# A change to a kernel

A Trainium2 kernel in raw Bass for eight cores. Each change is traced through the code before it is run; then its result is given, and at the end why.

## The inputs

The reference program's inputs, by name, type and shape, before any split over the cores:

~~~text
x: float32 [8, 112, 1024]
ctx_4096: float32 [8, 375, 1024]
L0_attn_W_in: float32 [4096, 1024]
L0_attn_conv_w: float32 [2048, 4]
L0_attn_conv_b: float32 [2048]
L0_attn_W_x: float32 [96, 2048]
L0_attn_W_dt: float32 [2048, 64]
L0_attn_b_dt: float32 [2048]
L0_attn_A_log: float32 [2048, 16]
L0_attn_D: float32 [2048]
L0_attn_W_out: float32 [1024, 2048]
L0_ffn_router_weight: float32 [64, 1024]
L0_ffn_router_bias: float32 [64]
L0_ffn_expert_bias: float32 [64, 1024]
~~~

## The kernel

This version passes the check below.

~~~python
import concourse.bass as bass
from concourse import mybir
from contextlib import ExitStack
F32 = mybir.dt.float32
ALU = mybir.AluOpType
ACT = mybir.ActivationFunctionType
AX = mybir.AxisListType
NCORES = 8
L, H = 112, 1024
DI, NS, R, KC = 2048, 16, 64, 4
SK, E = 375, 64
P = 128
NI, NK = DI // P, H // P
HALF = H // 2
SSM = R + 2 * NS
SC = SK // 3
LN_EPS, RMS_EPS = 1e-5, 1e-6
LOG_EXP = "natural_log_exp_and_others"
GT = 4
NG = NI // GT
ST = 2
NU = 4
SUBS = NI // ST
UPS = NS // NU
UNITS = SUBS * UPS
UPG = UNITS // NG
W = GT * L
RUNS = NU * ST
LAST = UNITS - UPS
GROUPS = SUBS + 1
LAG = 2
DECAYS, DRIVES, STATES = 2, 3, 4
SLOTS = 11
USES = [("x", t) for t in range(NI)] + [("gate", t) for t in range(NI)] + [("out", t) for t in range(NI)]
USE = {what: n for n, what in enumerate(USES)}
CONTEXT_AT = 2 * NI
PIECES = [[(0, 2), (2, 4), (4, 6), (6, 8)], [(0, 4), (4, 8)], [(0, 4), (4, 6), (6, 8)]]
BEFORE = [sum(len(p) for p in PIECES[:k]) for k in range(len(PIECES))]
QUARTER = H // 4
MEAN, VAR, LOGV, RSTD = range(24, 28)
TAKEN = -3.4028234663852886e38
WARM = 5
DT_PARTS = [(0, 2), (2, 4), (4, 8), (8, 12), (12, 16)]
BC_AT = 20
GATE_TILES = {2: [4], 3: [5], 5: [6, 7], 6: [8], 8: [9], 9: [10], 10: [11], 12: [12], 13: [13], 14: [14], 15: [15]}
DT_PE = {0: 1, 3: 2, 8: 3, 13: 4}
OUT_TILES = {17: [0], 18: [1, 2], 19: [3], 21: [4], 22: [5], 23: [6], 25: [7, 8], 26: [9], 27: [10], 29: [11], 31: [12]}
BACK_PE = {5.5: 0, 9.5: 1, 13.5: 2, 18: 3, 22: 4, 25.5: 5, 29.5: 6}
LATE_SUMS = [6, 10, 14, 15, 18, 19, 22, 26, 27, 31]
SOFT_ACT = {0.5: 1, 3.5: 2, 8.5: 3, 13.5: 4}
LOG_ACT = {1: 1, 5.5: 2, 9.5: 3, 15: 4}
GATE_ACT = {1.5: 0, 7: 1, 11.5: 2, 16: 3}
ROWS_ACT = {6: 0, 9.5: 1, 13.5: 2, 17: 3, 21.5: 4, 25.5: 5, 29: 6}
POOL_DRIVES = {1: 3, **{UPS * s: UPS * s + UPS - 1 for s in range(1, SUBS)}}
BY_POOL = sorted(POOL_DRIVES.values())
POOL_PAIRS = sorted({q // UPS for q in BY_POOL})
KMEAN_ACT = {19.5: 0, 20.5: 1, 23.5: 2}
STEP_DVE = {2.5: 1, 7: 2, 12.5: 3, 17: 4}
DRIVE_DVE = {3: 1, 7: 2, 15: 3, 22: 4}
GATE_DVE = {3: 0, 8: 1, 13: 2, 17.5: 3}
GATED_DVE = {7: 0, 11.5: 1, 15: 2, 19: 3, 23: 4, 27: 5, 30.5: 6}
CONST = {"conv_w": (0, NI * KC), "conv_b": (NI * KC, NI), "a_log": (NI * (KC + 1), NI * NS),
         "d_skip": (NI * (KC + 1 + NS), NI)}
NCONST = NI * (KC + 2 + NS)
def decoder_layer(nc, x, ctx, ctx_t, w_in, w_out, w_x, w_dt, consts, means, w_router, b_router, e_bias, out):
    bc_rows = nc.dram_tensor("bc_rows", (NS, 2 * L), F32, kind="Internal").ap()
    kmean_row = nc.dram_tensor("kmean_row", (SK,), F32, kind="Internal").ap()
    with ExitStack() as stack:
        def sb(name, shape):
            return stack.enter_context(nc.sbuf_tensor(name, shape, F32))
        def bank(name, banks=1):
            return stack.enter_context(nc.psum_tensor(name, [P, 512 * banks], F32))
        def sem(name):
            return stack.enter_context(nc.semaphore(name))
        rows = sb("rows", [L, H])
        xn = sb("xn", [L, H])
        xnT = sb("xnT", [P, NK, L])
        xs = sb("xs", [P, NI, L])
        xd = sb("xd", [P, NI, L])
        wr = sb("wr", [P, SLOTS, NK * P])
        wx = sb("wx", [P, NI, SSM])
        wdt = sb("wdt", [R + 1, DI])
        cst = sb("cst", [P, NCONST])
        a_neg = sb("a_neg", [P, NI, NS])
        mean_w = sb("mean_w", [SSM, SSM])
        ident = sb("ident", [P, P])
        ssm = sb("ssm", [SSM, L])
        ssm_sq = sb("ssm_sq", [SSM, L])
        ssm_rs = sb("ssm_rs", [SSM, 2, L])
        ts = sb("ts", [R + 1, L])
        bc = sb("bc", [SSM, L])
        bc_all = sb("bc_all", [P, NS, 2, L])
        b1 = sb("b1", [P, NU, L])
        soft = sb("soft", [P, 3, W])
        gate = sb("gate", [P, 3, W])
        sg = sb("sg", [P, NI, L])
        dt = sb("dt", [P, NI, L])
        u_pool = sb("u_pool", [P, 2, ST, L])
        drv = sb("drv", [P, DRIVES, RUNS, L])
        h = sb("h", [P, STATES, RUNS, L])
        y_t = sb("y_t", [L, 2, ST * P])
        v = sb("v", [P, NI, L])
        kT = sb("kT", [P, NK, SK])
        kv = sb("kv", [SC, 3, H])
        rw = sb("rw", [P, NK, E])
        rb = sb("rb", [P, E])
        eb = sb("eb", [E, H])
        ones = sb("ones", [P, 1])
        kmean = sb("kmean", [SC, 3])
        kmean_all = sb("kmean_all", [P, SK])
        logit = sb("logit", [L, E])
        eps = sb("eps", [P, 2])
        stats = sb("stats", [L, 3, 28])
        e_s = sb("e_s", [L, SK])
        eT = sb("eT", [SC, 3, L])
        sm = sb("sm", [L, 16])
        e_r = sb("e_r", [L, E])
        rest = sb("rest", [L, E])
        w_r = sb("w_r", [L, E])
        rT = sb("rT", [E, L])
        res = sb("res", [L, H])
        def const(name):
            at, n = CONST[name]
            return cst[:, at:at + n]
        cw = const("conv_w").rearrange("p (i k) -> p i k", i=NI)
        cb = const("conv_b")
        dsk = const("d_skip")
        D = [bank("decay0", 2), bank("decay1", 2)]
        U, YB = bank("u"), bank("y")
        M = [bank("shared0"), bank("shared1")]
        DA, DB = [d[:, 0:512] for d in D], [d[:, 512:1024] for d in D]
        decay = [d[:, 0:RUNS * L].rearrange("p (r t) -> p r t", r=RUNS) for d in D]
        u = U[:, 0:W].rearrange("p (j t) -> p j t", j=GT)
        Y = [YB[0:L, 0:ST * P]] * (SUBS - 1) + [YB[0:L, 0:P], DA[0][0:L, 0:P]]
        YT = [YB[:, ST * P:ST * (P + L)]] * (SUBS - 1) + [YB[:, ST * P:ST * P + L], DA[0][:, P:P + L]]
        OUT = M
        XB = [DA[0], DB[0], DA[1], DB[1]]
        XNT = [(M[0], M[1], U, YB), (DA[1], DB[1]), (DA[1], DB[1], YB)]
        SCORE, TURNED = DB[0], DA[0]
        ET = (DA[0], DA[1], DB[1])
        PV = (YB, U, M[0])
        MIX = (M[0], M[1], DA[1], DB[1])
        DT_BANK = (M[0], M[0], M[1], M[0], M[1])
        GATE_BANK = (M[1], M[0], M[1], M[0])
        x_in = [sem("x_in0"), sem("x_in1")]
        const_in, wx_in, wdt_in, mean_in = sem("const_in"), sem("wx_in"), sem("wdt_in"), sem("mean_in")
        w_in_sem = [sem(f"w_in{s}") for s in range(SLOTS)]
        kT_in, kv_in, rw_in, eb_in = sem("kT_in"), sem("kv_in"), sem("rw_in"), sem("eb_in")
        w_used = sem("w_used")
        setup = sem("setup")
        ones_ready = sem("ones_ready")
        decay_zero = sem("decay_zero")
        stat = sem("stat")
        mv_ready, lv_ready, rs_ready, xn_ready = sem("mv_ready"), sem("lv_ready"), sem("rs_ready"), sem("xn_ready")
        xT_full = sem("xT_full")
        xT_ready = sem("xT_ready")
        a_exp, a_ready = sem("a_exp"), sem("a_ready")
        conv_started, conv_step, x_silu = sem("conv_started"), sem("conv_step"), sem("x_silu")
        xd_ready = sem("xd_ready")
        ssm_full, ssm_copied, sq_ready, mean_full = sem("ssm_full"), sem("ssm_copied"), sem("sq_ready"), sem("mean_full")
        ms_log, ms_rs, ts_ready, bc_ready = sem("ms_log"), sem("ms_rs"), sem("ts_ready"), sem("bc_ready")
        b1_full, b1_copied = sem("b1_full"), sem("b1_copied")
        bc_full, bc_copied, bc_stored = sem("bc_full"), sem("bc_copied"), sem("bc_stored")
        bc_in = [sem(f"bc_in{c}") for c in range(1, UPS)]
        z_full, z_abs, z_exp, z_log = sem("z_full"), sem("z_abs"), sem("z_exp"), sem("z_log")
        dt_ready, u_ready = sem("dt_ready"), sem("u_ready")
        g_exp, g_log, g_sig, sg_ready = sem("g_exp"), sem("g_log"), sem("g_sig"), sem("sg_ready")
        pool_input, pool_drive = sem("pool_input"), sem("pool_drive")
        decay_ready, drive_done, scan_done, hc_done = sem("decay_ready"), sem("drive_done"), sem("scan_done"), sem("hc_done")
        summed, y_out, y_turned, v_ready = sem("summed"), sem("y_out"), sem("y_turned"), sem("v_ready")
        out_done = sem("out_done")
        x1_ready, s_full, max_ready, e_ready, rec_ready = (sem(n) for n in ("x1_ready", "s_full", "max_ready", "e_ready", "rec_ready"))
        eT_full, eT_ready, pv_full, x2_ready = (sem(n) for n in ("eT_full", "eT_ready", "pv_full", "x2_ready"))
        l_full, rmax_ready, er_ready, top = (sem(n) for n in ("l_full", "rmax_ready", "er_ready", "top"))
        wr_ready, wT_full, wT_ready, wsum_ready = (sem(n) for n in ("wr_ready", "wT_full", "wT_ready", "wsum_ready"))
        kmean_ready, kmean_stored, kmean_in = sem("kmean_ready"), sem("kmean_stored"), sem("kmean_in")
        kT_centred, wsum_full, rw_centred = sem("kT_centred"), sem("wsum_full"), sem("rw_centred")
        last_hc, l_ready, esum_ready = sem("last_hc"), sem("l_ready"), sem("esum_ready")
        mix_full, res_ready, stored = (sem(n) for n in ("mix_full", "res_ready", "stored"))
        x3_ready = [sem("x3_ready0"), sem("x3_ready1")]
        def dt_part(tile):
            return [first <= tile < end for first, end in DT_PARTS].index(True)
        def part_tiles(part):
            return slice(*DT_PARTS[part])
        def dt_columns(part):
            return (DT_PARTS[part][1] - DT_PARTS[part][0]) * L
        def drives(units):
            return units - len([q for q in BY_POOL if q < units])
        def run_of(q, r):
            if q < LAST:
                return ST * (q // UPS) + r % ST, NU * (q % UPS) + r // ST
            return NI - ST + (q - LAST) // 2, RUNS * ((q - LAST) % 2) + r
        def by_state(q, s):
            n0 = run_of(q, 0)[1]
            if q < LAST:
                return bc_all[:, n0:n0 + NU, s, :].unsqueeze(2).to_broadcast([P, NU, ST, L])
            return bc_all[:, n0:n0 + RUNS, s, :]
        def by_tile(q, pair):
            if q < LAST:
                return pair.unsqueeze(1).to_broadcast([P, NU, ST, L])
            i = run_of(q, 0)[0] % ST
            return pair[:, i:i + 1, :].to_broadcast([P, RUNS, L])
        def shaped(q, runs):
            return runs.rearrange("p (n i) t -> p n i t", i=ST) if q < LAST else runs
        def group(tile):
            return min(tile // ST, SUBS - 1) if tile < NI - 1 else SUBS
        def group_tiles(g):
            return slice(ST * g, ST * (g + 1)) if g < SUBS - 1 else slice(NI - GROUPS + g, NI - GROUPS + g + 1)
        def group_end(g):
            return UPS * (g + 1) if g < SUBS - 1 else UNITS - 2 * (GROUPS - 1 - g)
        def half(t, k):
            return t[:, k * HALF:(k + 1) * HALF]
        def quarter(t, k):
            return t[:, k * QUARTER:(k + 1) * QUARTER]
        block = stack.enter_context(nc.Block())
        @block.sync
        def _(sp):
            def load_tile(n):
                kind, t = USES[n]
                src = {"x": w_in[t], "gate": w_in[(NI + t) % (2 * NI)], "out": w_out[t % NI]}[kind]
                if n >= SLOTS:
                    sp.wait_ge(w_used, n - SLOTS + 1)
                sp.dma_start(wr[:, n % SLOTS, :], src).then_inc(w_in_sem[n % SLOTS], 16)
            for part in range(2):
                sp.dma_start(half(rows, part), half(x, part)).then_inc(x_in[part], 16)
            for n in range(len(USES)):
                load_tile(n)
                if n == NI - 1:
                    sp.dma_start(wx[:, :, :], w_x).then_inc(wx_in, 16)
                    sp.dma_start(wdt[:, :], w_dt).then_inc(wdt_in, 16)
                if n == BC_AT:
                    sp.wait_ge(bc_ready, 1)
                    sp.dma_start(bc_rows.rearrange("n (s t) -> (n s) t", s=2), bc[R:SSM, :]).then_inc(bc_stored, 16)
                    sp.wait_ge(bc_stored, 16)
                    for c in range(1, UPS):
                        part = bc_rows[c * NU:(c + 1) * NU, :].rearrange("n f -> (n f)")
                        sp.dma_start(bc_all[:, c * NU:(c + 1) * NU, :, :].rearrange("p n s t -> p (n s t)"),
                                     part.partition_broadcast(P)).then_inc(bc_in[c - 1], 16)
                if n == CONTEXT_AT:
                    sp.dma_start(kv[:, :, :], ctx.rearrange("(c p) n -> p c n", p=SC)).then_inc(kv_in, 16)
                    sp.dma_start(kT[:, :, :], ctx_t).then_inc(kT_in, 16)
                    sp.dma_start(rw[:, :, :], w_router).then_inc(rw_in, 16)
                    sp.dma_start(rb[:, :], b_router[0, :].partition_broadcast(P)).then_inc(rw_in, 16)
                    sp.dma_start(eb[:, :], e_bias).then_inc(eb_in, 16)
            sp.wait_ge(kmean_ready, 3)
            sp.dma_start(kmean_row.rearrange("(p c) -> p c", p=SC), kmean[:, :]).then_inc(kmean_stored, 16)
            sp.wait_ge(kmean_stored, 16)
            sp.dma_start(kmean_all[:, :], kmean_row.partition_broadcast(P)).then_inc(kmean_in, 16)
            sp.wait_ge(res_ready, 2)
            sp.dma_start(half(out, 0), half(res, 0)).then_inc(stored, 16)
            sp.wait_ge(res_ready, 4)
            sp.dma_start(quarter(out, 3), quarter(res, 3)).then_inc(stored, 16)
            sp.wait_ge(stored, 48)
        @block.gpsimd
        def _(pool):
            pool.memset(ident[:, :], 0.0).then_inc(setup, 1)
            pool.memset(eps[:, 0:1], LN_EPS)
            pool.memset(eps[:, 1:2], RMS_EPS).then_inc(setup, 1)
            pool.wait_ge(setup, 2)
            pool.affine_select(out=ident[:, :], in_=ident[:, :], compare_op=ALU.not_equal, fill=1.0, base=0,
                               pattern=[[-1, P]], channel_multiplier=1).then_inc(setup, 1)
            def skip(g):
                pool.wait_ge(x_silu, GT * (g + 1))
                tiles = slice(GT * g, GT * (g + 1))
                d = dsk[:, tiles].unsqueeze(2).to_broadcast([P, GT, L])
                pool.tensor_tensor(xd[:, tiles, :], xs[:, tiles, :], d, ALU.mult).then_inc(xd_ready, 1)
            pool.wait_ge(const_in, 16)
            for g in range(NG):
                skip(g)
            pool.wait_ge(xd_ready, NG)
            def pool_inputs(s):
                at = POOL_PAIRS.index(s)
                pool.wait_ge(dt_ready, dt_part(ST * s) + 1)
                if at >= 2:
                    pool.wait_ge(pool_drive, len([q for q in BY_POOL if q // UPS <= POOL_PAIRS[at - 2]]))
                tiles = slice(ST * s, ST * (s + 1))
                pool.tensor_tensor(u_pool[:, at % 2, :, :], dt[:, tiles, :], xs[:, tiles, :], ALU.mult).then_inc(pool_input, 1)
            def drive(q):
                at = POOL_PAIRS.index(q // UPS)
                if q < UPS:
                    pool.wait_ge(bc_in[q - 1], 16)
                pool.wait_ge(pool_input, at + 1)
                pool.wait_ge(scan_done, q - DRIVES + 1)
                pool.tensor_tensor(shaped(q, drv[:, q % DRIVES, :, :]), by_tile(q, u_pool[:, at % 2, :, :]),
                                   by_state(q, 0), ALU.mult).then_inc(pool_drive, 1)
            for q in range(UNITS - 1):
                if q in POOL_DRIVES and BY_POOL.index(POOL_DRIVES[q]) == len([d for d in BY_POOL if d // UPS < POOL_DRIVES[q] // UPS]):
                    pool_inputs(POOL_DRIVES[q] // UPS)
                if q == 0:
                    pool.wait_ge(bc_copied, 2)
                elif q < UPS:
                    pool.wait_ge(bc_in[q - 1], 16)
                pool.wait_ge(scan_done, q + 1)
                hc = shaped(q, h[:, q % STATES, :, :])
                pool.tensor_tensor(hc, hc, by_state(q, 1), ALU.mult).then_inc(hc_done, 1)
                if q in POOL_DRIVES:
                    drive(POOL_DRIVES[q])
            pool.wait_ge(kT_in, 16)
            pool.wait_ge(kmean_in, 16)
            for k in range(NK):
                keys = kT[:, k, :].rearrange("q (c p) -> q c p", p=SC)
                pool.tensor_tensor(keys, keys, kmean_all[:, :].rearrange("q (p c) -> q c p", p=SC), ALU.add).then_inc(kT_centred, 1)
        @block.scalar
        def _(act):
            def norm_scale(k):
                act.wait_ge(mv_ready, k + 1)
                act.activation(stats[:, k, LOGV:LOGV + 1], stats[:, k, VAR:VAR + 1], ACT.Ln, bias=eps[0:L, 0:1]).then_inc(lv_ready, 1)
                act.wait_ge(lv_ready, k + 1)
                act.activation(stats[:, k, RSTD:RSTD + 1], stats[:, k, LOGV:LOGV + 1], ACT.Exp, scale=-0.5).then_inc(rs_ready, 1)
            def norm_columns(k):
                for p, (a, b) in enumerate(PIECES[k]):
                    act.wait_ge(xT_full, BEFORE[k] + p + 1)
                    act.copy(xnT[:, a:b, :], XNT[k][p][:, 0:(b - a) * L]
                             .rearrange("p (k t) -> p k t", k=b - a)).then_inc(xT_ready, 1)
            act.preload_act_table_set(LOG_EXP)
            act.wait_ge(x_in[0], 16)
            act.dma_start(cst[:, :], consts).then_inc(const_in, 16)
            act.dma_start(mean_w[:, :], means).then_inc(mean_in, 16)
            act.wait_ge(setup, 3)
            norm_scale(0)
            norm_columns(0)
            act.wait_ge(const_in, 16)
            act.activation(a_neg[:, :, :].rearrange("p i n -> p (i n)"), const("a_log"), ACT.Exp).then_inc(a_exp, 1)
            def silu(i):
                act.wait_ge(conv_step, (KC - 1) * (i + 1))
                act.activation(xs[:, i, :], xs[:, i, :], ACT.Silu).then_inc(x_silu, 1)
            for i in range(NI):
                act.wait_ge(w_used, USE[("x", i)] + 1)
                act.activation(xs[:, i, :], XB[i % 4][:, 0:L], ACT.Identity, bias=cb[:, i:i + 1],
                               scale=cw[:, i, KC - 1:KC]).then_inc(conv_started, 1)
                if i:
                    silu(i - 1)
            silu(NI - 1)
            act.preload_act_table_set(LOG_EXP)
            act.wait_ge(ssm_full, 1)
            act.activation(ssm_sq[:, :], YB[0:SSM, 0:L], ACT.Square).then_inc(sq_ready, 1)
            act.copy(ssm[:, :], YB[0:SSM, 0:L]).then_inc(ssm_copied, 1)
            act.wait_ge(mean_full, 1)
            act.activation(ssm_rs[:, 0, :], M[0][0:SSM, 0:L], ACT.Ln, bias=eps[0:SSM, 1:2]).then_inc(ms_log, 1)
            act.wait_ge(ms_log, 1)
            act.activation(ssm_rs[:, 1, :], ssm_rs[:, 0, :], ACT.Exp, scale=-0.5).then_inc(ms_rs, 1)
            def soft_abs(p):
                act.wait_ge(z_full, p + 1)
                act.activation(soft[:, 0, 0:dt_columns(p)], DT_BANK[p][:, 0:dt_columns(p)], ACT.Abs).then_inc(z_abs, 1)
            def soft_exp(p):
                act.wait_ge(z_abs, p + 1)
                act.activation(soft[:, 1, 0:dt_columns(p)], soft[:, 0, 0:dt_columns(p)], ACT.Exp, scale=-1.0).then_inc(z_exp, 1)
            def soft_log(p):
                act.wait_ge(z_exp, p + 1)
                if p:
                    act.wait_ge(dt_ready, p)
                act.activation(soft[:, 2, 0:dt_columns(p)], soft[:, 1, 0:dt_columns(p)], ACT.Ln, bias=1.0).then_inc(z_log, 1)
            def gate_exp(g):
                act.wait_ge(w_used, USE[("gate", GT * g + GT - 1)] + 1)
                act.activation(gate[:, 0, :], GATE_BANK[g][:, 0:W], ACT.Exp, scale=-1.0).then_inc(g_exp, 1)
            def gate_log(g):
                act.wait_ge(g_exp, g + 1)
                act.activation(gate[:, 1, :], gate[:, 0, :], ACT.Ln, bias=1.0).then_inc(g_log, 1)
            def gate_sigmoid(g):
                act.wait_ge(g_log, g + 1)
                if g:
                    act.wait_ge(sg_ready, g)
                act.activation(gate[:, 2, :], gate[:, 1, :], ACT.Exp, scale=-1.0).then_inc(g_sig, 1)
            def bc_copy(s):
                act.wait_ge(bc_full, s + 1)
                act.copy(bc_all[:, 0:NU, s, :], YB[:, 0:NU * L].rearrange("p (n t) -> p n t", n=NU)).then_inc(bc_copied, 1)
            def decays(q, parts):
                for r in parts:
                    tile, n = run_of(q, r)
                    if r == 0:
                        act.wait_ge(dt_ready, dt_part(tile) + 1)
                        if q >= DECAYS:
                            act.wait_ge(scan_done, q - DECAYS + 1)
                    ins = act.activation(decay[q % DECAYS][:, r, 1:L], dt[:, tile, 1:L], ACT.Exp,
                                         scale=a_neg[:, tile, n:n + 1])
                    if r == RUNS - 1:
                        ins.then_inc(decay_ready, 1)
            def y_rows(g):
                act.wait_ge(summed, group_end(g))
                if g >= 2:
                    act.wait_ge(y_turned, g - 1)
                act.copy(y_t[:, g % 2, 0:Y[g].shape[1]], Y[g]).then_inc(y_out, 1)
            def context_mean(c):
                if c == 0:
                    act.wait_ge(kv_in, 16)
                    act.wait_ge(dt_ready, len(DT_PARTS))
                else:
                    act.wait_ge(kmean_ready, c)
                act.activation(soft[0:SC, :, :].rearrange("p s t -> p (s t)")[:, 0:H], kv[:, c, :], ACT.Identity,
                               scale=-1.0 / H, accum_out=kmean[:, c:c + 1]).then_inc(kmean_ready, 1)
            def beside(q):
                if q in ROWS_ACT:
                    y_rows(ROWS_ACT[q])
                if q in SOFT_ACT:
                    soft_abs(SOFT_ACT[q])
                    soft_exp(SOFT_ACT[q])
                if q in LOG_ACT:
                    soft_log(LOG_ACT[q])
                if q in GATE_ACT:
                    gate_exp(GATE_ACT[q])
                    gate_log(GATE_ACT[q])
                    gate_sigmoid(GATE_ACT[q])
                if q in KMEAN_ACT:
                    context_mean(KMEAN_ACT[q])
            soft_abs(0)
            soft_exp(0)
            soft_log(0)
            bc_copy(0)
            act.wait_ge(decay_zero, 1)
            act.wait_ge(a_ready, 1)
            decays(0, range(RUNS))
            bc_copy(1)
            act.wait_ge(decay_zero, 2)
            for q in range(UNITS):
                if q < UNITS - 1:
                    decays(q + 1, range(RUNS // 2))
                beside(q)
                if q < UNITS - 1:
                    decays(q + 1, range(RUNS // 2, RUNS))
                beside(q + 0.5)
            y_rows(GROUPS - 2)
            y_rows(GROUPS - 1)
            norm_columns(1)
            norm_scale(1)
            act.wait_ge(max_ready, 1)
            for n, (a, b) in enumerate(((0, SC), (SC, SK))):
                act.activation(e_s[:, a:b], SCORE[0:L, a:b], ACT.Exp, bias=sm[:, 0:1],
                               scale=stats[:, 1, RSTD:RSTD + 1], accum_out=sm[:, 10 + n:11 + n]).then_inc(e_ready, 1)
            norm_columns(2)
            norm_scale(2)
            act.wait_ge(rmax_ready, 1)
            act.activation(e_r[:, :], logit[:, :], ACT.Exp, bias=sm[:, 3:4], accum_out=sm[:, 4:5]).then_inc(er_ready, 1)
            act.wait_ge(wT_full, 1)
            act.copy(rT[:, :], TURNED[0:E, 0:L]).then_inc(wT_ready, 1)
            act.wait_ge(wsum_ready, 4)
            act.activation(half(xn, 1), half(rows, 1), ACT.Identity, bias=sm[:, 9:10], scale=sm[:, 8:9]).then_inc(x3_ready[1], 1)
            act.wait_ge(res_ready, 3)
            act.dma_start(quarter(out, 2), quarter(res, 2)).then_inc(stored, 16)
        @block.tensor
        def _(pe):
            def turn(o, i, start=True, stop=True):
                k = i.shape[0]
                return pe.matmul(o, lhsT=i, rhs=ident[0:k, 0:k], start=start, stop=stop, is_transpose=True)
            def rows_turn(k, src, ready, p):
                pe.wait_ge(ready, p + 1)
                a, b = PIECES[k][p]
                for j in range(a, b):
                    last = turn(XNT[k][p][:, (j - a) * L:(j - a + 1) * L], src[:, j * P:(j + 1) * P])
                last.then_inc(xT_full, 1)
            def weights(what):
                n = USE[what]
                pe.wait_ge(w_in_sem[n % SLOTS], 16 * (n // SLOTS + 1))
                return wr[:, n % SLOTS, :]
            def project(what, o, ks=range(NK)):
                w = weights(what) if ks[0] == 0 else wr[:, USE[what] % SLOTS, :]
                for k in ks:
                    last = pe.matmul(o, lhsT=w[:, k * P:(k + 1) * P], rhs=xnT[:, k, :], start=(k == 0), stop=(k == NK - 1))
                if ks[-1] == NK - 1:
                    last.then_inc(w_used, 1)
            def x_tile(i, ks=range(NK)):
                if i >= 4 and ks[0] == 0:
                    pe.wait_ge(conv_step, (KC - 1) * (i - 3))
                project(("x", i), XB[i % 4][:, 0:L], ks)
            def ssm_tile(i):
                pe.wait_ge(x_silu, i + 1)
                last = pe.matmul(YB[0:SSM, 0:L], lhsT=wx[:, i, :], rhs=xs[:, i, :], start=(i == 0), stop=(i == NI - 1))
                if i == NI - 1:
                    last.then_inc(ssm_full, 1)
            def gate_tile(t, ks=range(NK)):
                g, j = t // GT, t % GT
                if j == 0 and ks[0] == 0:
                    if g:
                        pe.wait_ge(dt_ready, g + 1)
                project(("gate", t), GATE_BANK[g][:, j * L:(j + 1) * L], ks)
            def dt_tiles(p):
                if p == 1:
                    pe.wait_ge(dt_ready, 1)
                if p >= 2:
                    pe.wait_ge(sg_ready, p - 1)
                for j, t in enumerate(range(*DT_PARTS[p])):
                    last = pe.matmul(DT_BANK[p][:, j * L:(j + 1) * L], lhsT=wdt[:, t * P:(t + 1) * P], rhs=ts[:, :],
                                     start=True, stop=True)
                last.then_inc(z_full, 1)
            def broadcast(s, first, o):
                for n in range(NU):
                    row = R + 2 * (first + n) + s
                    last = pe.matmul(o[:, n * L:(n + 1) * L], lhsT=ident[R:SSM, row:row + 1].to_broadcast([2 * NS, P]),
                                     rhs=bc[R:SSM, :], start=True, stop=True)
                return last
            def sum_states(q):
                tile = run_of(q, 0)[0]
                g = group(tile)
                first = q == (group_end(g - 1) if g else 0)
                if q == 0:
                    pe.wait_ge(bc_copied, 2)
                if first:
                    if 0 < g < GROUPS - 1:
                        pe.wait_ge(v_ready, g)
                    tiles = range(*group_tiles(g).indices(NI))
                    pe.wait_ge(xd_ready, tile // GT + 1)
                    if g == GROUPS - 1:
                        pe.wait_ge(hc_done, q + 1)
                    for i, t in enumerate(tiles):
                        turn(Y[g][:, i * P:(i + 1) * P], xd[:, t, :], start=(i == 0), stop=False)
                if q < UNITS - 1:
                    pe.wait_ge(hc_done, q + 1)
                for r in range(RUNS):
                    if q == UNITS - 1 and r % (RUNS // 2) == 0:
                        pe.wait_ge(last_hc, r // (RUNS // 2) + 1)
                    i = r % ST if q < LAST else 0
                    last = turn(Y[g][:, i * P:(i + 1) * P], h[:, q % STATES, r, :], start=False,
                                stop=(q + 1 == group_end(g) and r == RUNS - 1))
                last.then_inc(summed, 1)
            def y_back(g):
                pe.wait_ge(y_out, g + 1)
                for i in range(Y[g].shape[1] // P):
                    last = turn(YT[g][:, i * L:(i + 1) * L], y_t[:, g % 2, i * P:(i + 1) * P])
                last.then_inc(y_turned, 1)
            def out_tile(t, parts=range(2)):
                if t == 0:
                    pe.wait_ge(sg_ready, NG)
                    pe.wait_ge(dt_ready, len(DT_PARTS))
                w = weights(("out", t))
                pe.wait_ge(v_ready, group(t) + 1)
                for k in parts:
                    last = pe.matmul(OUT[k][0:L, :], lhsT=v[:, t, :], rhs=w[:, k * HALF:(k + 1) * HALF],
                                     start=(t == 0), stop=(t == NI - 1))
                    if t == NI - 1:
                        last.then_inc(out_done, 1)
                if t < NI - ST and k == 1:
                    last.then_inc(w_used, 1)
            def router_sums():
                pe.wait_ge(rw_in, 32)
                for k in range(NK):
                    last = pe.matmul(OUT[1][:, 0:E], lhsT=ones[:, :].to_broadcast([P, P]), rhs=rw[:, k, :],
                                     start=(k == 0), stop=(k == NK - 1))
                last.then_inc(wsum_full, 1)
            def keep_warm(count, o):
                for _ in range(count):
                    pe.matmul(o[:, 0:P], lhsT=ident[:, :], rhs=ident[:, :], start=True, stop=True)
            pe.wait_ge(setup, 3)
            keep_warm(14, YB)
            rows_turn(0, xn, xn_ready, 0)
            for p, (a, b) in enumerate(PIECES[0]):
                if p + 1 < len(PIECES[0]):
                    rows_turn(0, xn, xn_ready, p + 1)
                pe.wait_ge(xT_ready, p + 1)
                x_tile(0, range(a, b))
            for i in range(1, NI):
                x_tile(i)
            pe.wait_ge(wx_in, 16)
            for i in range(NI):
                ssm_tile(i)
            gate_tile(0, range(0, 3))
            pe.wait_ge(mean_in, 16)
            pe.wait_ge(sq_ready, 1)
            pe.matmul(M[0][0:SSM, 0:L], lhsT=mean_w[:, :], rhs=ssm_sq[:, :], start=True, stop=True).then_inc(mean_full, 1)
            gate_tile(0, range(3, 7))
            pe.wait_ge(wdt_in, 16)
            pe.wait_ge(ones_ready, 2)
            pe.wait_ge(ts_ready, 1)
            dt_tiles(0)
            pe.wait_ge(bc_ready, 1)
            pe.wait_ge(ssm_copied, 1)
            broadcast(0, 0, YB).then_inc(bc_full, 1)
            broadcast(0, NU, DA[1]).then_inc(b1_full, 1)
            pe.wait_ge(bc_copied, 1)
            broadcast(1, 0, YB).then_inc(bc_full, 1)
            gate_tile(0, range(7, 8))
            gate_tile(1)
            gate_tile(2)
            for q in range(UNITS):
                if q in DT_PE:
                    dt_tiles(DT_PE[q])
                if q == 0:
                    gate_tile(3)
                if q >= LAG and q not in LATE_SUMS:
                    sum_states(q - LAG)
                if q in BACK_PE:
                    y_back(BACK_PE[q])
                for t in GATE_TILES.get(q, []):
                    gate_tile(t)
                for t in OUT_TILES.get(q, []):
                    out_tile(t)
                if q + 0.5 in BACK_PE:
                    y_back(BACK_PE[q + 0.5])
                if q in LATE_SUMS:
                    sum_states(q - LAG)
            out_tile(NI - 3, [0])
            y_back(GROUPS - 2)
            out_tile(NI - 3, [1])
            sum_states(UNITS - 2)
            sum_states(UNITS - 1)
            out_tile(NI - 2, [0])
            y_back(GROUPS - 1)
            out_tile(NI - 2, [1])
            out_tile(NI - 1, [0])
            rows_turn(1, rows, x1_ready, 0)
            out_tile(NI - 1, [1])
            for p, (a, b) in enumerate(PIECES[1]):
                pe.wait_ge(xT_ready, BEFORE[1] + p + 1)
                for k in range(a, b):
                    pe.wait_ge(kT_centred, k + 1)
                    last = pe.matmul(SCORE[0:L, 0:SK], lhsT=xnT[:, k, :], rhs=kT[:, k, :], start=(k == 0), stop=(k == NK - 1))
                    if k == 1:
                        rows_turn(1, rows, x1_ready, 1)
            last.then_inc(s_full, 1)
            router_sums()
            for c in range(3):
                pe.wait_ge(e_ready, min(c, 1) + 1)
                turn(ET[c][0:SC, 0:L], e_s[:, c * SC:(c + 1) * SC]).then_inc(eT_full, 1)
            for p, (at, n) in enumerate(((0, HALF), (HALF, QUARTER), (HALF + QUARTER, QUARTER))):
                for c in range(3):
                    if p == 2 and c == 0:
                        rows_turn(2, rows, x2_ready, 0)
                    pe.wait_ge(eT_ready, c + 1)
                    last = pe.matmul(PV[p][0:L, 0:n], lhsT=eT[:, c, :], rhs=kv[:, c, at:at + n],
                                     start=(c == 0), stop=(c == 2))
                last.then_inc(pv_full, 1)
            pe.wait_ge(rw_centred, 1)
            rows_turn(2, rows, x2_ready, 1)
            for p, (a, b) in enumerate(PIECES[2]):
                pe.wait_ge(xT_ready, BEFORE[2] + p + 1)
                for k in range(a, b):
                    if k == 2:
                        rows_turn(2, rows, x2_ready, 2)
                    last = pe.matmul(SCORE[0:L, 0:E], lhsT=xnT[:, k, :], rhs=rw[:, k, :], start=(k == 0), stop=(k == NK - 1))
            last.then_inc(l_full, 1)
            keep_warm(WARM, YB)
            pe.wait_ge(wr_ready, 1)
            turn(TURNED[0:E, 0:L], w_r[:, :]).then_inc(wT_full, 1)
            pe.wait_ge(wT_ready, 1)
            pe.wait_ge(eb_in, 16)
            for p in range(4):
                pe.matmul(MIX[p][0:L, 0:QUARTER], lhsT=rT[:, :], rhs=quarter(eb, p),
                          start=True, stop=True).then_inc(mix_full, 1)
        @block.vector
        def _(dve):
            def moments(k, p, columns):
                dve.bn_stats(stats[:, k, 6 * p:6 * p + 6], columns).then_inc(stat, 1)
            def norm_stats(k, pieces, total):
                dve.wait_ge(stat, total)
                dve.bn_aggr(stats[:, k, MEAN:VAR + 1], stats[:, k, 0:6 * pieces]).then_inc(mv_ready, 1)
            dve.memset(ts[R:R + 1, :], 1.0).then_inc(ones_ready, 1)
            dve.memset(ones[:, :], 1.0).then_inc(ones_ready, 1)
            for part in range(2):
                dve.wait_ge(x_in[part], 16)
                moments(0, part, half(rows, part))
            norm_stats(0, 2, 2)
            dve.wait_ge(rs_ready, 1)
            for p in range(4):
                dve.tensor_scalar(quarter(xn, p), quarter(rows, p), stats[:, 0, MEAN:MEAN + 1], stats[:, 0, RSTD:RSTD + 1],
                                  ALU.subtract, ALU.mult).then_inc(xn_ready, 1)
            dve.wait_ge(a_exp, 1)
            dve.tensor_scalar(a_neg[:, :, :], a_neg[:, :, :], -1.0, None, ALU.mult).then_inc(a_ready, 1)
            dve.wait_ge(const_in, 16)
            for i in range(NI):
                dve.wait_ge(conv_started, i + 1)
                for back in range(1, KC):
                    if back > 1:
                        dve.wait_ge(conv_step, (KC - 1) * i + back - 1)
                    dve.scalar_tensor_tensor(xs[:, i, back:L], XB[i % 4][:, 0:L - back],
                                             cw[:, i, KC - 1 - back:KC - back], xs[:, i, back:L],
                                             ALU.mult, ALU.add).then_inc(conv_step, 1)
            dve.wait_ge(conv_step, (KC - 1) * NI)
            def restart(s):
                dve.memset(decay[s][:, :, 0:1], 0.0).then_inc(decay_zero, 1)
            restart(0)
            dve.wait_ge(ssm_copied, 1)
            dve.wait_ge(ms_rs, 1)
            dve.tensor_tensor(ts[0:R, :], ssm[0:R, :], ssm_rs[0:R, 1, :], ALU.mult).then_inc(ts_ready, 1)
            dve.tensor_tensor(bc[R:SSM, :], ssm[R:SSM, :], ssm_rs[R:SSM, 1, :], ALU.mult).then_inc(bc_ready, 1)
            def step_sizes(p):
                o = dt[:, part_tiles(p), :].rearrange("p i t -> p (i t)")
                dve.wait_ge(z_log, p + 1)
                dve.scalar_tensor_tensor(o, DT_BANK[p][:, 0:dt_columns(p)], 0.0, soft[:, 2, 0:dt_columns(p)],
                                         ALU.max, ALU.add).then_inc(dt_ready, 1)
            def drive_inputs(p):
                first, end = DT_PARTS[p]
                j = first % GT
                dve.wait_ge(dt_ready, p + 1)
                if first // GT:
                    dve.wait_ge(drive_done, drives(UPG * (first // GT)))
                dve.tensor_tensor(u[:, j:j + end - first, :], dt[:, part_tiles(p), :], xs[:, part_tiles(p), :],
                                  ALU.mult).then_inc(u_ready, 1)
            def silu_gate(g):
                dve.wait_ge(g_sig, g + 1)
                dve.tensor_tensor(sg[:, GT * g:GT * (g + 1), :].rearrange("p i t -> p (i t)"), GATE_BANK[g][:, 0:W],
                                  gate[:, 2, :], ALU.mult).then_inc(sg_ready, 1)
            def gated(g):
                tiles = group_tiles(g)
                dve.wait_ge(y_turned, g + 1)
                dve.wait_ge(sg_ready, tiles.start // GT + 1)
                dve.tensor_tensor(v[:, tiles, :].rearrange("p i t -> p (i t)"), YT[g],
                                  sg[:, tiles, :].rearrange("p i t -> p (i t)"), ALU.mult).then_inc(v_ready, 1)
            def drive(q):
                sub = q // UPS
                p = dt_part(ST * sub)
                dve.wait_ge(u_ready, p + 1)
                if q == 0:
                    dve.wait_ge(bc_copied, 1)
                elif q == 1:
                    dve.wait_ge(b1_copied, 1)
                elif q < UPS:
                    dve.wait_ge(bc_in[q - 1], 16)
                if q >= DRIVES:
                    dve.wait_ge(scan_done, q - DRIVES + 1)
                i0 = ST * (sub % 2)
                b_n = b1[:, :, :].unsqueeze(2).to_broadcast([P, NU, ST, L]) if q == 1 else by_state(q, 0)
                dve.tensor_tensor(shaped(q, drv[:, q % DRIVES, :, :]), by_tile(q, u[:, i0:i0 + ST, :]), b_n,
                                  ALU.mult).then_inc(drive_done, 1)
            def scan(q):
                dve.wait_ge(decay_ready, q + 1)
                if q in BY_POOL:
                    dve.wait_ge(pool_drive, BY_POOL.index(q) + 1)
                else:
                    dve.wait_ge(drive_done, drives(q + 1))
                if q >= STATES:
                    dve.wait_ge(summed, q - STATES + 1)
                dve.tensor_tensor_scan(h[:, q % STATES, :, :].rearrange("p r t -> p (r t)"),
                                       D[q % DECAYS][:, 0:RUNS * L],
                                       drv[:, q % DRIVES, :, :].rearrange("p r t -> p (r t)"),
                                       0.0, ALU.mult, ALU.add).then_inc(scan_done, 1)
            def beside(q):
                if q in STEP_DVE:
                    step_sizes(STEP_DVE[q])
                if q in DRIVE_DVE:
                    drive_inputs(DRIVE_DVE[q])
                if q in GATE_DVE:
                    silu_gate(GATE_DVE[q])
                if q in GATED_DVE:
                    gated(GATED_DVE[q])
            step_sizes(0)
            drive_inputs(0)
            drive(0)
            dve.wait_ge(b1_full, 1)
            dve.tensor_copy(b1[:, :, :].rearrange("p n t -> p (n t)"), DA[1][:, 0:NU * L]).then_inc(b1_copied, 1)
            dve.wait_ge(b1_copied, 1)
            restart(1)
            for q in range(UNITS):
                beside(q)
                if UPS - 1 <= q < UNITS - 1 and q + 1 not in BY_POOL:
                    drive(q + 1)
                beside(q + 0.5)
                scan(q)
                if q < UPS - 1 and q + 1 not in BY_POOL:
                    drive(q + 1)
                if q == UNITS - 1:
                    dve.wait_ge(scan_done, UNITS)
                    for a, b in ((0, RUNS // 2), (RUNS // 2, RUNS)):
                        hc = h[:, q % STATES, a:b, :]
                        dve.tensor_tensor(hc, hc, by_state(q, 1)[:, a:b, :], ALU.mult).then_inc(last_hc, 1)
            gated(GROUPS - 2)
            gated(GROUPS - 1)
            for part in range(2):
                dve.wait_ge(out_done, part + 1)
                dve.tensor_tensor(half(rows, part), half(rows, part), OUT[part][0:L, :], ALU.add).then_inc(x1_ready, 1)
            for part in range(2):
                dve.wait_ge(x1_ready, part + 1)
                moments(1, part, half(rows, part))
            norm_stats(1, 2, 4)
            dve.wait_ge(s_full, 1)
            dve.reduce_max(sm[:, 7:8], SCORE[0:L, 0:SK], AX.X, negate=True).then_inc(top, 1)
            dve.wait_ge(top, 1)
            dve.wait_ge(rs_ready, 2)
            dve.tensor_tensor(sm[:, 0:1], sm[:, 7:8], stats[:, 1, RSTD:RSTD + 1], ALU.mult).then_inc(max_ready, 1)
            for c in range(3):
                dve.wait_ge(eT_full, c + 1)
                dve.tensor_copy(eT[:, c, :], ET[c][0:SC, 0:L]).then_inc(eT_ready, 1)
            dve.wait_ge(e_ready, 2)
            dve.tensor_tensor(sm[:, 1:2], sm[:, 10:11], sm[:, 11:12], ALU.add).then_inc(esum_ready, 1)
            dve.wait_ge(esum_ready, 1)
            dve.reciprocal(sm[:, 2:3], sm[:, 1:2]).then_inc(rec_ready, 1)
            dve.wait_ge(wsum_full, 1)
            dve.scalar_tensor_tensor(rw[:, :, :], OUT[1][:, 0:E].unsqueeze(1).to_broadcast([P, NK, E]), -1.0 / H, rw[:, :, :],
                                     ALU.mult, ALU.add).then_inc(rw_centred, 1)
            dve.wait_ge(rec_ready, 1)
            for p, (at, n) in enumerate(((0, HALF), (HALF, QUARTER), (HALF + QUARTER, QUARTER))):
                dve.wait_ge(pv_full, p + 1)
                dve.scalar_tensor_tensor(rows[:, at:at + n], PV[p][0:L, 0:n], sm[:, 2:3],
                                         rows[:, at:at + n], ALU.mult, ALU.add).then_inc(x2_ready, 1)
                dve.wait_ge(x2_ready, p + 1)
                for m in range(at // QUARTER, (at + n) // QUARTER):
                    moments(2, m, quarter(rows, m))
            norm_stats(2, 4, 8)
            dve.wait_ge(l_full, 1)
            dve.wait_ge(rs_ready, 3)
            dve.scalar_tensor_tensor(logit[:, :], SCORE[0:L, 0:E], stats[:, 2, RSTD:RSTD + 1], rb[0:L, :],
                                     ALU.mult, ALU.add).then_inc(l_ready, 1)
            dve.wait_ge(l_ready, 1)
            dve.max(sm[:, 8:16], logit[:, :]).then_inc(top, 1)
            dve.wait_ge(top, 2)
            dve.tensor_scalar(sm[:, 3:4], sm[:, 8:9], -1.0, None, ALU.mult).then_inc(rmax_ready, 1)
            dve.match_replace(rest[:, :], sm[:, 8:16], logit[:, :], TAKEN).then_inc(top, 1)
            dve.wait_ge(top, 3)
            dve.wait_ge(er_ready, 1)
            dve.scalar_tensor_tensor(w_r[:, :], rest[:, :], TAKEN, e_r[:, :], ALU.is_equal, ALU.mult).then_inc(wr_ready, 1)
            dve.reciprocal(sm[:, 5:6], sm[:, 4:5]).then_inc(top, 1)
            dve.wait_ge(wr_ready, 1)
            dve.reduce_sum(sm[:, 7:8], w_r[:, :], AX.X).then_inc(wsum_ready, 1)
            dve.wait_ge(wsum_ready, 1)
            dve.wait_ge(top, 4)
            dve.tensor_scalar(sm[:, 6:7], sm[:, 7:8], sm[:, 5:6], stats[:, 2, RSTD:RSTD + 1], ALU.mult, ALU.mult).then_inc(wsum_ready, 1)
            dve.wait_ge(wsum_ready, 2)
            dve.tensor_scalar(sm[:, 8:9], sm[:, 6:7], 1.0, None, ALU.add).then_inc(wsum_ready, 1)
            dve.tensor_scalar(sm[:, 9:10], sm[:, 6:7], stats[:, 2, MEAN:MEAN + 1], -1.0, ALU.mult, ALU.mult).then_inc(wsum_ready, 1)
            dve.wait_ge(wsum_ready, 4)
            dve.tensor_scalar(half(xn, 0), half(rows, 0), sm[:, 8:9], sm[:, 9:10], ALU.mult, ALU.add).then_inc(x3_ready[0], 1)
            for p in range(4):
                dve.wait_ge(x3_ready[p // 2], 1)
                dve.wait_ge(mix_full, p + 1)
                dve.scalar_tensor_tensor(quarter(res, p), MIX[p][0:L, 0:QUARTER], sm[:, 5:6], quarter(xn, p),
                                         ALU.mult, ALU.add).then_inc(res_ready, 1)
def kernel(**inputs):
    import numpy as np
    import concourse.bacc as bacc
    from concourse.bass_utils import run_bass_kernel_spmd
    a = {k: np.asarray(v) for k, v in inputs.items()}
    def channels(w):
        return w.reshape(NI, P, -1).transpose(1, 0, 2).reshape(P, -1)
    rows = np.concatenate([np.arange(R), R + np.arange(2 * NS).reshape(2, NS).T.reshape(-1)])
    shared = {
        "w_in": a["L0_attn_W_in"].reshape(2 * NI, P, NK, P).transpose(0, 3, 2, 1).reshape(2 * NI, P, NK * P),
        "w_out": a["L0_attn_W_out"].T.reshape(NI, P, H),
        "w_x": a["L0_attn_W_x"][rows].reshape(SSM, NI, P).transpose(2, 1, 0),
        "w_dt": np.concatenate([a["L0_attn_W_dt"].T, a["L0_attn_b_dt"].reshape(1, DI)], 0),
        "consts": np.concatenate([channels(a["L0_attn_conv_w"]), channels(a["L0_attn_conv_b"]),
                                  channels(a["L0_attn_A_log"]), channels(a["L0_attn_D"])], 1),
        "means": np.kron(np.ones((SSM // 2, SSM // 2)), np.eye(2)).astype(np.float32) / NS,
        "w_router": a["L0_ffn_router_weight"].reshape(E, NK, P).transpose(2, 1, 0),
        "b_router": a["L0_ffn_router_bias"].reshape(1, E),
        "e_bias": a["L0_ffn_expert_bias"],
    }
    shared["means"][:R, :], shared["means"][:, :R] = 0.0, 0.0
    shared["means"][:R, :R] = 1.0 / R
    shared = {k: np.ascontiguousarray(w) for k, w in shared.items()}
    ctx_t = a["ctx_4096"].reshape(NCORES, SK, NK, P).transpose(0, 3, 2, 1)
    in_maps = [{"x": np.ascontiguousarray(a["x"][c]), "ctx": np.ascontiguousarray(a["ctx_4096"][c]),
                "ctx_t": np.ascontiguousarray(ctx_t[c]), **shared} for c in range(NCORES)]
    nc = bacc.Bacc("TRN2", target_bir_lowering=False, num_devices=NCORES)
    order = ("x", "ctx", "ctx_t", "w_in", "w_out", "w_x", "w_dt", "consts", "means", "w_router", "b_router", "e_bias")
    args = [nc.dram_tensor(k, in_maps[0][k].shape, F32, kind="ExternalInput").ap() for k in order]
    args.append(nc.dram_tensor("out", (L, H), F32, kind="ExternalOutput").ap())
    decoder_layer(nc, *args)
    r = run_bass_kernel_spmd(nc, in_maps, core_ids=list(range(NCORES)))
    return np.stack([r.results[c]["out"] for c in range(NCORES)])
~~~

## The check

Each version is built for the chip and then run in the instruction-level simulator with its race detector on. The run must end, and the outputs must be finite and agree with the reference within bounds. A version can fail by a data race, a semaphore race, a deadlock, NaN or inf, wrong values, a read of memory that it has not written, or a refusal by the build. The simulator fills memory that was never written with NaN and refuses most reads of bytes that still belong to an earlier tile. The race detector takes semaphore waits and drains, with what follows from them, as order. Queue order serves between TensorE's matmuls and transposes, except in the row-tile case below; on another engine it does not order a compute instruction's write after an earlier compute instruction's read, whatever the distance. It also counts as data races, when nothing orders them, two engines on one PSUM bank and 32-partition quadrant, reads included; two matmuls from different row tiles of one tiling mode into one bank and quadrant; and two Pool instructions in which different Q7 cores both read or both write the same 16 partitions, the cores being counted from each operand's start partition. A wait on an engine's compute instruction covers its earlier compute instructions. Most reads of SBUF or PSUM bytes last written under another tensor's name are refused, padding included.

## Change 1, to the kernel above

~~~diff
--- before.py
+++ after.py
@@ -131,8 +131,8 @@
         DA, DB = [d[:, 0:512] for d in D], [d[:, 512:1024] for d in D]
         decay = [d[:, 0:RUNS * L].rearrange("p (r t) -> p r t", r=RUNS) for d in D]
         u = U[:, 0:W].rearrange("p (j t) -> p j t", j=GT)
-        Y = [YB[0:L, 0:ST * P]] * (SUBS - 1) + [YB[0:L, 0:P], DA[0][0:L, 0:P]]
-        YT = [YB[:, ST * P:ST * (P + L)]] * (SUBS - 1) + [YB[:, ST * P:ST * P + L], DA[0][:, P:P + L]]
+        Y = [YB[0:L, 0:ST * P]] * (SUBS - 1) + [YB[0:L, 0:P], U[0:L, 0:P]]
+        YT = [YB[:, ST * P:ST * (P + L)]] * (SUBS - 1) + [YB[:, ST * P:ST * P + L], U[:, P:P + L]]
         OUT = M
         XB = [DA[0], DB[0], DA[1], DB[1]]
         XNT = [(M[0], M[1], U, YB), (DA[1], DB[1]), (DA[1], DB[1], YB)]
@@ -175,7 +175,7 @@
         wr_ready, wT_full, wT_ready, wsum_ready = (sem(n) for n in ("wr_ready", "wT_full", "wT_ready", "wsum_ready"))
         kmean_ready, kmean_stored, kmean_in = sem("kmean_ready"), sem("kmean_stored"), sem("kmean_in")
         kT_centred, wsum_full, rw_centred = sem("kT_centred"), sem("wsum_full"), sem("rw_centred")
-        last_hc, l_ready, esum_ready = sem("last_hc"), sem("l_ready"), sem("esum_ready")
+        near_hc, last_hc, l_ready, esum_ready = sem("near_hc"), sem("last_hc"), sem("l_ready"), sem("esum_ready")
         mix_full, res_ready, stored = (sem(n) for n in ("mix_full", "res_ready", "stored"))
         x3_ready = [sem("x3_ready0"), sem("x3_ready1")]
         def dt_part(tile):
@@ -291,6 +291,11 @@
                 elif q < UPS:
                     pool.wait_ge(bc_in[q - 1], 16)
                 pool.wait_ge(scan_done, q + 1)
+                if q == UNITS - 2:
+                    for a, b in ((0, RUNS // 2), (RUNS // 2, RUNS)):
+                        hc = h[:, q % STATES, a:b, :]
+                        pool.tensor_tensor(hc, hc, by_state(q, 1)[:, a:b, :], ALU.mult).then_inc(near_hc, 1)
+                    continue
                 hc = shaped(q, h[:, q % STATES, :, :])
                 pool.tensor_tensor(hc, hc, by_state(q, 1), ALU.mult).then_inc(hc_done, 1)
                 if q in POOL_DRIVES:
@@ -487,30 +492,31 @@
                     last = pe.matmul(o[:, n * L:(n + 1) * L], lhsT=ident[R:SSM, row:row + 1].to_broadcast([2 * NS, P]),
                                      rhs=bc[R:SSM, :], start=True, stop=True)
                 return last
-            def sum_states(q):
+            def sum_states(q, runs=range(RUNS)):
                 tile = run_of(q, 0)[0]
                 g = group(tile)
-                first = q == (group_end(g - 1) if g else 0)
+                first = q == (group_end(g - 1) if g else 0) and runs[0] == 0
                 if q == 0:
                     pe.wait_ge(bc_copied, 2)
                 if first:
                     if 0 < g < GROUPS - 1:
                         pe.wait_ge(v_ready, g)
+                    if g == GROUPS - 1:
+                        pe.wait_ge(drive_done, drives(UNITS))
                     tiles = range(*group_tiles(g).indices(NI))
                     pe.wait_ge(xd_ready, tile // GT + 1)
-                    if g == GROUPS - 1:
-                        pe.wait_ge(hc_done, q + 1)
                     for i, t in enumerate(tiles):
                         turn(Y[g][:, i * P:(i + 1) * P], xd[:, t, :], start=(i == 0), stop=False)
-                if q < UNITS - 1:
+                if q < UNITS - 2:
                     pe.wait_ge(hc_done, q + 1)
-                for r in range(RUNS):
-                    if q == UNITS - 1 and r % (RUNS // 2) == 0:
-                        pe.wait_ge(last_hc, r // (RUNS // 2) + 1)
+                for r in runs:
+                    if q >= UNITS - 2 and r % (RUNS // 2) == 0:
+                        pe.wait_ge(near_hc if q == UNITS - 2 else last_hc, r // (RUNS // 2) + 1)
                     i = r % ST if q < LAST else 0
                     last = turn(Y[g][:, i * P:(i + 1) * P], h[:, q % STATES, r, :], start=False,
                                 stop=(q + 1 == group_end(g) and r == RUNS - 1))
-                last.then_inc(summed, 1)
+                if r == RUNS - 1:
+                    last.then_inc(summed, 1)
             def y_back(g):
                 pe.wait_ge(y_out, g + 1)
                 for i in range(Y[g].shape[1] // P):
@@ -551,11 +557,11 @@
             pe.wait_ge(wx_in, 16)
             for i in range(NI):
                 ssm_tile(i)
-            gate_tile(0, range(0, 3))
+            gate_tile(0, range(0, 2))
             pe.wait_ge(mean_in, 16)
             pe.wait_ge(sq_ready, 1)
             pe.matmul(M[0][0:SSM, 0:L], lhsT=mean_w[:, :], rhs=ssm_sq[:, :], start=True, stop=True).then_inc(mean_full, 1)
-            gate_tile(0, range(3, 7))
+            gate_tile(0, range(2, 5))
             pe.wait_ge(wdt_in, 16)
             pe.wait_ge(ones_ready, 2)
             pe.wait_ge(ts_ready, 1)
@@ -566,7 +572,7 @@
             broadcast(0, NU, DA[1]).then_inc(b1_full, 1)
             pe.wait_ge(bc_copied, 1)
             broadcast(1, 0, YB).then_inc(bc_full, 1)
-            gate_tile(0, range(7, 8))
+            gate_tile(0, range(5, 8))
             gate_tile(1)
             gate_tile(2)
             for q in range(UNITS):
@@ -589,8 +595,9 @@
             out_tile(NI - 3, [0])
             y_back(GROUPS - 2)
             out_tile(NI - 3, [1])
-            sum_states(UNITS - 2)
-            sum_states(UNITS - 1)
+            for runs in (range(RUNS // 2), range(RUNS // 2, RUNS)):
+                sum_states(UNITS - 2, runs)
+                sum_states(UNITS - 1, runs)
             out_tile(NI - 2, [0])
             y_back(GROUPS - 1)
             out_tile(NI - 2, [1])
@@ -717,7 +724,10 @@
                     dve.wait_ge(drive_done, drives(q + 1))
                 if q >= STATES:
                     dve.wait_ge(summed, q - STATES + 1)
-                dve.tensor_tensor_scan(h[:, q % STATES, :, :].rearrange("p r t -> p (r t)"),
+                states = h[:, q % STATES, :, :] if q < UNITS - 1 else decay[(q - 1) % DECAYS]
+                if q == UNITS - 1:
+                    dve.wait_ge(scan_done, q)
+                dve.tensor_tensor_scan(states.rearrange("p r t -> p (r t)"),
                                        D[q % DECAYS][:, 0:RUNS * L],
                                        drv[:, q % DRIVES, :, :].rearrange("p r t -> p (r t)"),
                                        0.0, ALU.mult, ALU.add).then_inc(scan_done, 1)
@@ -748,8 +758,8 @@
                 if q == UNITS - 1:
                     dve.wait_ge(scan_done, UNITS)
                     for a, b in ((0, RUNS // 2), (RUNS // 2, RUNS)):
-                        hc = h[:, q % STATES, a:b, :]
-                        dve.tensor_tensor(hc, hc, by_state(q, 1)[:, a:b, :], ALU.mult).then_inc(last_hc, 1)
+                        dve.tensor_tensor(h[:, q % STATES, a:b, :], decay[(q - 1) % DECAYS][:, a:b, :],
+                                          by_state(q, 1)[:, a:b, :], ALU.mult).then_inc(last_hc, 1)
             gated(GROUPS - 2)
             gated(GROUPS - 1)
             for part in range(2):
~~~

### Trace

1. Hunks in diff order.
 - `Y[8]` and `YT[8]` move from `DA[0]` to bank `U`: columns 0:128 and 128:240.
 - A semaphore `near_hc` is added.
 - Pool splits unit 30's product into two halves on `near_hc`, then `continue`.
 - `sum_states` takes `runs`; its waits and its `summed` increment change, and group 8 waits on `drive_done`.
 - `gate_tile(0, ...)` is split 0:2, 2:5, 5:8 instead of 0:3, 3:7, 7:8.
 - Units 30 and 31 are summed in interleaved halves.
 - Scan 31 writes its states to `decay[0]` (PSUM, both banks of `D[0]`) after an added `scan_done` wait.
 - The final DVE products read `decay[0]` and write `h` slot 3.

2. Constants: UNITS=32, UPS=4, LAST=28, GROUPS=9, RUNS=8. Units 28 and 29 are tile 14 (group 7); units 30 and 31 are tile 15 (group 8). `group_end(7)` = 32-2 = 30 and `group_end(8)` = 32. `Y` has 7+2 = 9 entries, so index 8 is the U entry.

3. Does anything still use bank U when PE opens group 8? The DVE holds `u` there: `drive_inputs` writes it and `drive` reads it. PE now runs `pe.wait_ge(drive_done, drives(UNITS))`. `BY_POOL` is 3, 7, ..., 31, eight units, so `drives(32)` = 24. The DVE issues `drive` for 0, 1, 2, then three per sub up to 30: 32-8 = 24 increments. The 24th is `drive(30)`, issued in iteration 29, and it is the last reader of `u`. The last write is `drive_inputs(4)` at 22, before it and covered by `u_ready`. Pool's drives use `u_pool` in SBUF. The wait therefore ends every DVE access to U, by address and by bank, and it is reachable because `drive(30)` needs only scan 27 and u.

4. The later life of U. PE sums into columns 0:128, with the first turn `start=True` and all others False. ACT's `y_rows(8)` waits `summed` 32, then increments `y_out` to 9. PE's `y_back(8)` waits `y_out` 9 before writing columns 128:240 of the same bank. The DVE's `gated(8)` waits `y_turned` 9. PE's next use, `PV[1] = U`, lies behind `out_tile(15)`, which waits `v_ready` 9, set by `gated(8)`. One engine at a time holds the bank. The `start=True` of `y_back` clears written-bits over the bank, as the Trainium skill's PSUM page states, but the sum in U is finished and copied by then. All bytes are under the one name "u".

5. Is `v_ready` needed for group 8? The condition `0 < g < GROUPS - 1` skips it, as group 8 shares no bank with group 7: YB holds `YT[7]` while U holds `Y[8]`. PE filling U beside `gated(7)` reading YB is two banks.

6. Pool, q=30, the last trip of `range(31)`. It waits `scan_done` 31, then forms `h[:, 2, 0:4, :]` and `h[:, 2, 4:8, :]`. `by_state(30, 1)` is `bc_all[:, 0:8, 1, :]`, shape [128, 8, 112]; slices of four match. The halves are disjoint and start at partition 0, so each Q7 core keeps its own partitions. Does `continue` lose a drive? `POOL_DRIVES` keys are 1, 4, 8, ..., 28; 30 is not one. Does anyone still want `hc_done` 31? The only waiter is `sum_states`, now under `q < UNITS - 2`, asking for at most 30 (q=29). Units 0..29 provide 30.

7. `sum_states` trips.
 - q=0: `runs` is 0..7, `first` is true, and `summed` is incremented at r=7.
 - q=16: `hc_done` 17, one increment, as formerly.
 - q=29, issued at loop index 31: `hc_done` 30, stop at `group_end(7)`=30, `summed` 30. This releases `y_rows(7)` and then `y_back(7)`.
 - Tail: (30, 0..3) has `first` true and waits `drive_done` 24, `xd_ready` 4, `near_hc` 1; it ends at r=3 with no increment.
 - (31, 0..3) waits `last_hc` 1.
 - (30, 4..7) has `runs[0]` = 4, so the xd turn is not repeated; it waits `near_hc` 2 and increments `summed` to 31.
 - (31, 4..7) waits `last_hc` 2 and increments to 32, with stop at r=7.
 Each of the 16 runs enters the sum once, beside one xd turn.

8. Can the interleaving deadlock? `last_hc` needs scan 31, which waits `summed` 28, `decay_ready` 32 and `pool_drive` 8. `summed` 28 comes from unit 27, issued before the tail. Pool's `drive(31)`, at q=28, waits `scan_done` 29. ACT's `decays(31)` waits `scan_done` 30. None needs `summed` 31. `gated(7)` comes after `last_hc` on the DVE, and PE needs `v_ready` 8 only at `out_tile(14)`, after the tail. No cycle.

9. Scan 31: `states` is `decay[30 % 2]` = `decay[0]`, 8×112 = 896 fp32 columns over the two banks of `D[0]`. Inputs are `D[1]` (PSUM) and `drv` slot 1 (SBUF). The PSUM page allows a VectorE write of a 4-byte dtype and at most one PSUM tensor input; both hold. The bank limit is stated for a matmul output, and the scan already reads a 896-column PSUM operand. The PSUM reshape back to `p (r t)` is contiguous.

10. Who else touches `D[0]` then? Scan 30 reads it as decay on the DVE itself. Queue order would not cover this write after read, but `dve.wait_ge(scan_done, q)` asks for 31, which includes scan 30. ACT's last write there is `decays(30)`, covered by `decay_ready` 31; `decays(31)` writes `D[1]`, and no unit 32 exists. PE no longer puts `Y[8]` there. Its next write is `SCORE` in `DB[0]`, behind `x1_ready`, a DVE increment after the final products. `rows_turn(1)` into `D[1]` sits behind the same semaphore.

11. Final products: `dve.wait_ge(scan_done, UNITS)` makes the states in `decay[0]` complete, column 0 of each run included since the scan writes all 896. Each instruction has one PSUM input, one SBUF input and an SBUF output. `h` slot 3 last held unit 27. Is PE done reading it? The scan's kept `summed` wait, 31-4+1 = 28, covers unit 27, and through `hc_done` 28 Pool's write too. PE then reads slot 3 after `last_hc`; the two halves are disjoint.

12. Gate split: pieces 0:2, 2:5, 5:8 cover k = 0..7 once. The `weights` wait comes with `ks[0] == 0`, start at k=0, stop and `w_used` at k=7. The partial sum stays in `M[1]`; between the pieces PE writes `M[0]`, YB and `DA[1]` only, so no `start` clears its bits. Waits between pieces are unchanged.

13. `near_hc` has one producer (Pool) and one waiter (PE), with values 1 and 2; there is no reset. It adds one semaphore to roughly a hundred, against the 256 on the core, of which some are reserved.

14. Weighing: no fault remains. The riskiest new access is scan 31 overwriting the decay buffer that scan 30 read, closed by `dve.wait_ge(scan_done, q)`. Next is PE entering bank U, closed by the `drive_done` wait of 24. The residual doubt is a builder rule on a scan whose output spans two PSUM banks. The forecast is that the version passes.

Verdict before the run: it passes the check (chance of passing: 90 in 100).

### Result

The version passed the check.

## Why change 1 passed

A near version failed with a data race:

~~~text
RaceCondition: Single-core race (core 0)
WRITE(decay0) without proper synchronization with prior op READ(decay0) which is DVE instruction #139, but this WRITE is only synchronized with DVE instructions through #137.
Prior Instruction I-2139 : DVE TensorScalarPtr wait:S[summed]>=27 out=[dt.float32@h_set+1792:[[3584, 128], [1, 896]]] in=[dt.float32@decay0_set:[[1024, 128], [1, 896]], 0, dt.float32@drv_set:[[2688, 128], [1, 896]]] op0=AluOpType.mult reverse0=False op1=AluOpType.add reverse1=False apply_transpose=False is_tensor_scalar_addr=False is_scalar_tensor_tensor=True is_tensor_tensor_scan=True negate_second_output=False  update:S[scan_done]++1
[cut]
~~~

From that version to this one:

~~~diff
--- before.py
+++ after.py
@@ -726,4 +726,6 @@
                     dve.wait_ge(summed, q - STATES + 1)
                 states = h[:, q % STATES, :, :] if q < UNITS - 1 else decay[(q - 1) % DECAYS]
+                if q == UNITS - 1:
+                    dve.wait_ge(scan_done, q)
                 dve.tensor_tensor_scan(states.rearrange("p r t -> p (r t)"),
                                        D[q % DECAYS][:, 0:RUNS * L],
~~~

The riskiest new access is scan 31 writing its states over `decay[0]`, the buffer that scan 30 reads as its decay operand. Both run on VectorE. The check's rule is that, off TensorE, queue order does not order a write after an earlier read, so program order there is not enough. The line that keeps it right is `dve.wait_ge(scan_done, q)` with q = 31, since the 31st increment comes from scan 30.

The near version lacks only that `if` and its wait. Its message names a `READ(decay0)` by I-2139, a tensor_tensor_scan with `wait:S[summed]>=27` writing `h_set+1792`. 30-4+1 = 27, and slot 2 starts at 2×896 = 1792, so the reader is scan 30. The writer's instruction is cut; it is scan 31, the only added writer of `decay[0]`, and the wait that removed the race stands just before it.

"Only synchronized ... through #137" fits too. `decays(31)` waits `scan_done` 30, which is scan 29, and scan 31 inherits that through `decay_ready` 32. Only `gated(6)` lies between scans 29 and 30, so scan 29 counts as #137 and scan 30 as #139.

The other moves hold. Bank U is entered after `drive_done` reaches 24, its last reader being `drive(30)`, and `h` slot 3 is rewritten after `summed` 28.

The trace in hindsight. The forecast was right. Step 10 decided it: it asked whether scan 31's write could overtake scan 30's read and closed it with the `scan_done` wait of 31, the line whose absence failed the near version. Recounted and standing: 24 drives on VectorE, 8 on Pool, `group_end` 30 and 32, `hc_done` at most 30, `summed` 28 for scan 31. Step 9 rested partly on an unprinted builder rule, that a scan may write 896 columns across two PSUM banks; the pass settles that doubt for the build and simulator, while its behaviour on a chip is not run.

To carry over. When a VectorE instruction is redirected to write a buffer that an earlier VectorE instruction reads, check for a semaphore wait that covers that reader itself, and not only one inherited through another engine that stops short of that reader, here at #137 where the reader is #139.
